# State-space scan block followed by a routed mixture-of-experts layer

A Trainium2 kernel in raw Bass, and a series of changes to it. Each change is traced through the code, then its result is given.

The kernel normalises, projects and convolves the input in 8 chunks, then runs a selective scan in 32 units per batch: PE replicates the two drive terms into `bank_d` and `bank_u`, ACT exponentiates `bank_d`, DVE forms `dbu` and scans into `hst`, and Pool or DVE multiplies by `crep` into `ch_`. PE sums the products into `bank_y` with `reduce`, and DVE adds the skip term, multiplies by the gate and adds PE's output projection to `acc`. Expert tiles are interleaved with the scan: SP loads rows and weights, PE, ACT and DVE compute 13 tiles for each of the first three batches, and in the last batch Pool gathers the results and DVE adds them to `acc`. Every engine runs its own in-order program over the same slot numbers. Counting semaphores order them, some of them started above zero by the `CREDITS` that SP adds at the beginning.

## The inputs

The reference program's inputs, by name, type and shape:

~~~text
L0_attn_x: float32 [4, 1024, 128]
L0_attn_in_proj_w: float32 [256, 128]
L0_attn_in_proj_b: float32 [256]
L0_attn_conv_w: float32 [128, 1, 4]
L0_attn_conv_b: float32 [128]
L0_attn_x_proj_w: float32 [96, 128]
L0_attn_x_proj_b: float32 [96]
L0_attn_dt_proj_w: float32 [128, 64]
L0_attn_dt_proj_b: float32 [128]
L0_attn_A_log: float32 [1, 16]
L0_attn_D_param: float32 [128]
L0_attn_out_proj_w: float32 [128, 128]
L0_attn_out_proj_b: float32 [128]
L0_attn_skip_proj_w: float32 [128, 128]
L0_attn_skip_proj_b: float32 [128]
L0_ffn_rms_w: float32 [128]
L0_ffn_gate_w: float32 [8, 128]
L0_ffn_W1: float32 [8, 128, 512]
L0_ffn_b1: float32 [8, 512]
L0_ffn_W2: float32 [8, 512, 128]
L0_ffn_b2: float32 [8, 128]
~~~

## The kernel

This version passes the check below. Parts that the changes do not touch are left out, as marked.

~~~python
from contextlib import ExitStack
import concourse.bass as bass
from concourse import mybir
F32 = mybir.dt.float32
BF16 = mybir.dt.bfloat16
I32 = mybir.dt.int32
ALU = mybir.AluOpType
ACT = mybir.ActivationFunctionType
AX_X = mybir.AxisListType.X
P = 128
B, T, D = 4, 1024, 128
N = 16
K = 4
R = 64
E, F = 8, 512
L = 512
HALVES = T // L
CH = B * HALVES
BPC = L // P
NB = CH * BPC
EC = P // N
UNITS = D // EC
UB = UNITS * HALVES
QUADS = 4
FC = F // P
TILES = NB + E - 1
TPB = TILES // (B - 1)
assert TPB * (B - 1) == TILES
LN_EPS, RMS_EPS = 1e-5, 1e-6
SOFTPLUS_CUT = 30.0
ROOT_MAGIC = float(0x5F3759DF)
RING_B, RING_P = 4, 8
GAT = 4 * F // P
AHEAD = 2
HEAD = 4
assert HEAD <= UNITS
DVE_P = {15, 31}
DVE_P_LAST = {15, 31, 14, 30, 5, 7, 9, 11, 13, 17, 19, 21, 23, 25, 27, 29}
assert all(w >= HEAD for w in DVE_P | DVE_P_LAST)
SLOT_HIDDEN = (4, 6, 8, 10, 12, 14, 17, 20, 22, 24, 26, 29, 32)
SLOT_DOWN = (7, 9, 11, 13, 15, 19, 21, 23, 25, 27, 30, 33, 35)
SLOT_TURN = (HEAD,) + SLOT_HIDDEN[:-1]
SLOT_GATE = SLOT_HIDDEN[1:] + (34,)
assert len(SLOT_HIDDEN) == len(SLOT_DOWN) == TPB and max(SLOT_DOWN) < UB + HEAD
def tiles_at(slots, b, w, first_one, last):
    if w < HEAD:
        return [] if first_one else [(b - 1, i) for i in range(TPB) if slots[i] == w + UB]
    return [] if last else [(b, i) for i in range(TPB) if slots[i] == w]
SLOT_HI, SLOT_REST, SLOT_MID, SLOT_LO, SLOT_STORE, SLOT_STACK = 0, 1, 3, 4, 6, 8
SLOT_B, SLOT_C = (4, 5), (5, 9)
SLOTS_SUM = (6, 11, 14)
SLOT_SUM_LAST, SLOT_PROJECT = 0, 2
def batches(engine, slot):
    for w in range(HEAD):
        slot(0, w, True, False)
    with engine.Fori(0, B - 1) as b:
        for w in range(HEAD, UB):
            slot(b, w, False, False)
        for w in range(HEAD):
            slot(b + 1, w, False, False)
    for w in range(HEAD, UB):
        slot(B - 1, w, False, True)
FIRST_GATHER, EXTRA_GATHER, GATHER_LAG = 5, 17, 5
def gathers(w):
    def until(v):
        return min(NB, sum(1 + (x in DVE_P_LAST and x >= EXTRA_GATHER) for x in range(FIRST_GATHER, v)))
    return list(range(until(w), until(w + 1)))
def combines(w):
    def until(v):
        return min(NB, sum(len(gathers(x)) for x in range(0, v - GATHER_LAG)))
    return list(range(until(w), until(w + 1)))
def before(units, w):
    return sum(1 for x in units if x < w)
def block_program(nc, x, w_in, w_x, w_dt, w_out, w_skip, w_gate, w_exp, b1b2, cols, out_b2,
                  ident_in, strict_in, sel_in, blocksel_in, red_in, first_in, tile_in, out):
    pool_units = [w for w in range(UB) if w not in DVE_P]
    pool_last = [w for w in range(UB) if w not in DVE_P_LAST]
    NP, ND = len(pool_units), len(DVE_P)
    with ExitStack() as ctx:
        def sb(name, shape, dt=F32):
            return ctx.enter_context(nc.sbuf_tensor(name, shape, dt))
        def sem(name):
            return ctx.enter_context(nc.semaphore(name))
        acc = sb("acc", [P, NB, D])
        dd = sb("dd", [P, CH, 2, L])
        xc = sb("xc", [P, CH, L])
        sres = sb("sres", [P, CH, L])
        hst = sb("hst", [P, UNITS, L])
        xr = hst[:, UNITS // 2:UNITS, :].rearrange("p u (j d) -> p (u j) d", d=D)
        dbu = sb("dbu", [P, RING_B, L])
        ch_ = sb("ch", [P, RING_P, L])
        brep = sb("brep", [P, HALVES, L])
        crep = sb("crep", [P, HALVES, L])
        parts = sb("parts", [P, 3, 2 * L], BF16)
        rest = sb("rest", [P, 2 * L])
        stack = sb("stack", [P, HALVES, 4, 2, L], BF16)
        y1 = sb("y1", [P, L])
        yg = sb("yg", [P, L])
        wst = sb("wst", [P, 2, 2 * F])
        b1st = sb("b1st", [3 * FC, 2, P], BF16)
        b2st = sb("b2st", [3, 2, D], BF16)
        blocksel = sb("blocksel", [3 * FC, F], BF16)
        xs = sb("xs", [P, 2, D])
        xsT = sb("xsT", [P, P])
        th = sb("th", [P, F])
        hid = sb("hid", [P, 2, F])
        ysb = sb("ysb", [P, 2, D])
        xin = [dbu[:, 0:2, :].rearrange("p a l -> p (a l)")[:, 0:L + K - 1],
               dbu[:, 2:4, :].rearrange("p a l -> p (a l)")[:, 0:L + K - 1]]
        xn = xr
        conv = [ch_[:, i, :] for i in range(2)]
        low = [ch_[0:R, 2 + i, :] for i in range(2)]
        gat = wst[:, :, :].rearrange("p s (j d) -> p (s j) d", d=D)
        ident = sb("ident", [P, P])
        strict = sb("strict", [P, P])
        ones = sb("ones", [P, P])
        sel = sb("sel", [P, P], BF16)
        red = sb("red", [P, 4, 32])
        win = sb("win", [P, 2 * D])
        wx = sb("wx", [P, R + 2 * P])
        wdt = sb("wdt", [R, D])
        wout = sb("wout", [P, D])
        wsg = sb("wsg", [P, D + E])
        col = sb("col", [P, 10 + K])
        lowb, rms, cw = col[0:R, 8:9], col[:, 9:10], col[:, 10:10 + K]
        ob = sb("ob", [2, D])
        bias_rep = sb("bias_rep", [P, D])
        nega = sb("nega", [P, 2])
        onesb = sb("onesb", [3, P], BF16)
        bb = wst[0:E, :, :].rearrange("p s f -> p (s f)")[:, 0:3 * (F + D)].rearrange("p (k f) -> p k f", k=3)
        bbp = crep[0:E, :, :].bitcast(BF16).rearrange("p h t -> p (h t)")[:, 0:3 * (F + D)].rearrange("p (k f) -> p k f", k=3)
        stats = sb("stats", [P, NB, 6])
        mv = sb("mv", [P, NB, 2])
        sm = sb("sm", [P, 12, NB])
        rt = hst[:, 2:5, :].rearrange("p u l -> p (u l)").rearrange("p (k e j) -> p k e j", k=6, e=E)
        first = sb("first", [P, E, NB])
        cnt = sb("cnt", [P, 6, E])
        cnti = sb("cnti", [P, E], I32)
        posi = sb("posi", [P, NB], I32)
        tilec = yg[0:1, 0:TILES * E].rearrange("p (t e) -> p t e", e=E)
        tcmp = y1[0:1, 0:TILES * E].rearrange("p (t e) -> p t e", e=E)
# ... lines 142 to 146 left out
        bank = [ctx.enter_context(nc.psum_tensor(f"bank{i}", [P, 512], F32)) for i in range(8)]
        bank_d, bank_u, bank_y, bank_h, bank_m, bank_f = bank[0:2], bank[2:4], bank[4], bank[5], bank[6], bank[7]
        rows_in = nc.dram_tensor("rows_in", [TILES * P, D], F32, kind="Internal").ap()
        rows_out = nc.dram_tensor("rows_out", [TILES * P, D], F32, kind="Internal").ap()
        bias_parts = nc.dram_tensor("bias_parts", [E, 3, F + D], BF16, kind="Internal").ap()
        part_rows = nc.dram_tensor("part_rows", [D, 3, 2, L], BF16, kind="Internal").ap()
# ... lines 153 to 164 left out
        parts_stored = sem("parts_stored")
        stack_in = sem("stack_in")
        out_stored = sem("out_stored")
        const_made = sem("const_made")
# ... lines 169 to 211 left out
        repu = sem("repu")
        exped = sem("exped")
        mulb = sem("mulb")
        scanned = sem("scanned")
        pool_p = sem("pool_p")
        dve_p = sem("dve_p")
        reduced = sem("reduced")
        y1_made = sem("y1_made")
        yg_made = sem("yg_made")
# ... lines 221 to 229 left out
        crep_ready = sem("crep_ready")
        xs_turned = sem("xs_turned")
        xs_copied = sem("xs_copied")
        hidden = sem("hidden")
        tanh_made = sem("tanh_made")
        gated = sem("gated")
        down = sem("down")
        ys_copied = sem("ys_copied")
        combined = sem("combined")
        GATE_CONSTS = [(ident, ident_in), (wsg[:, D:], w_gate), (col, cols)]
        PROJ_CONSTS = [(win, w_in), (wsg[:, 0:D], w_skip), (ob, out_b2)]
        CONSTS = [(bb[:, 0, :], b1b2), (wx, w_x), (wdt, w_dt), (wout, w_out), (strict, strict_in), (rest[:, 0:P], sel_in),
                  (rest[0:3 * FC, P:P + F], blocksel_in),
                  (red, red_in), (first, first_in), (tilec, tile_in)]
        x_blocks = x.rearrange("b (n p) d -> p (b n) d", p=P)
        out_blocks = out.rearrange("b (n p) d -> p (b n) d", p=P)
        BANKS, GROUPS, SLOTS = 2, 2, 2
        CREDITS = [(scanned, BANKS), (mulb, BANKS), (reduced, GROUPS), (down, SLOTS), (hidden, SLOTS), (xs_turned, SLOTS),
                   (gated, 1), (acc_added, 2),
                   (y1_made, 1), (ys_copied, 1), (pool_p, NP), (dve_p, ND), (ys_stored[0], 16), (ys_stored[1], 16)]
        def dd_of(c):
            if isinstance(c, int):
                return dd[:, c, :, :].rearrange("p w t -> p (w t)")
            return dd[:, bass.ds(c, 1), :, :].rearrange("p a w t -> p (a w t)")
        def row_of(tile, c):
            if isinstance(c, int):
                return tile[:, c, :]
            return tile[:, bass.ds(c, 1), :].rearrange("p a t -> p (a t)")
        def skip_banks(c):
            return (4, 7) if c % 2 else (2, 3)
        def blocks_of(c):
            if isinstance(c, int):
                return acc[:, BPC * c:BPC * c + BPC, :]
            return acc[:, bass.ds(c * BPC, BPC), :]
        block = ctx.enter_context(nc.Block())
        @block.sync
        def _(sp):
            for credited, n in CREDITS:
                sp.sem_inc(credited, n)
            for c in range(CH):
# ... lines 270 to 286 left out
            def store_parts(c):
                sp.wait_ge(lo_made, c + 1)
                if not (isinstance(c, int) and c == 0):
                    sp.wait_ge(repd, UNITS * (c - 1) + 1)
                    sp.wait_ge(repu, UNITS * (c - 1) + 1)
                sp.dma_start(part_rows.rearrange("d k w t -> d (k w t)"),
                             parts[:, :, :].rearrange("p k t -> p (k t)")).then_inc(parts_stored, 16)
            def load_stack(c, h):
                sp.wait_ge(parts_stored, 16 * (c + 1))
                for q in range(QUADS):
                    rows = part_rows[32 * q:32 * q + 32].rearrange("(m e) k w t -> (e k) m (w t)", m=4)
                    sp.dma_start(stack[32 * q:32 * q + 3 * EC, h, :, :, :].rearrange("p m w t -> p m (w t)"),
                                 rows).then_inc(stack_in, 16)
            store_parts(0)
            load_stack(0, 0)
# ... lines 302 to 305 left out
            def load_rows(b, i):
                t, s = b * TPB + i, i % 2
                sp.wait_ge(xs_turned, t + (1 if i else 2))
                sp.dma_start(xs[:, s, :], rows_in[bass.ds(t * P, P), :]).then_inc(tile_x_in[s], 16)
            def of_expert(b, i):
                e = sp.value_load(tei[0:1, bass.ds(b * TPB + i, 1)], min_val=0, max_val=E - 1)
                weights[i] = w_exp[bass.ds(e, 1)].rearrange("a p f -> p (a f)")
                biases[i] = bias_parts[bass.ds(e, 1)].rearrange("a k f -> k (a f)")
            def load_w1(b, i):
                t, s = b * TPB + i, i % 2
                of_expert(b, i)
                sp.wait_ge(hidden, t + (1 if i else 2))
                sp.dma_start(wst[:, s, 0:F], weights[i][:, 0:F]).then_inc(tile_w1_in[s], 16)
                sp.dma_start(b1st[:, s, :], biases[i][:, 0:F].rearrange("k (f p) -> k f p", p=P)).then_inc(tile_w1_in[s], 16)
            def load_w2(b, i):
                t, s = b * TPB + i, i % 2
                if i == 0:
                    of_expert(b, i)
                sp.wait_ge(down, t + (1 if i else 2))
                sp.dma_start(wst[:, s, F:], weights[i][:, F:]).then_inc(tile_w2_in[s], 16)
                sp.dma_start(b2st[:, s, :], biases[i][:, F:]).then_inc(tile_w2_in[s], 16)
            def store_rows(b, i):
                t, s = b * TPB + i, i % 2
                sp.wait_ge(ys_copied, t + 1 + 1)
                sp.dma_start(rows_out[bass.ds(t * P, P), :], ysb[:, s, :]).then_inc(ys_stored[s], 16)
            def store_late_rows(b):
                for i in range(TPB):
                    if SLOT_DOWN[i] + 1 >= UB:
                        store_rows(b, i)
            def start(b):
                load_rows(b, 0)
                load_w1(b, 0)
                load_rows(b, 1)
            def batch(b, last):
                for w in range(UB):
                    h, u = divmod(w, UNITS)
                    if not last:
                        for i in range(TPB):
                            if w == SLOT_HIDDEN[i] - 3 and i:
                                load_w1(b, i)
                                if i + 1 < TPB:
                                    load_rows(b, i + 1)
                            if w == min(SLOT_DOWN[i] - 3, UB - 1):
                                load_w2(b, i)
                            if w == SLOT_DOWN[i] + 1:
                                store_rows(b, i)
                    if not (last and h == HALVES - 1):
                        if u == SLOT_STORE:
                            store_parts(b * HALVES + h + 1)
                        if u == SLOT_STACK:
                            load_stack(b * HALVES + h + 1, (h + 1) % 2)
            start(0)
            with sp.Fori(0, B - 2) as b:
# ... lines 359 to 371 left out
        def _(pool):
# ... lines 373 to 380 left out
            def bias(n, ins):
                ins.then_inc(bsplit, 1)
                pool.wait_ge(bsplit, n)
# ... lines 384 to 402 left out
            def split_rest(c):
                pool.wait_ge(hi_made, c + 1)
                pool.tensor_tensor(rest[:, :], dd_of(c), parts[:, 0, :], ALU.subtract).then_inc(rest_made, 1)
            def split_lo(c):
                pool.wait_ge(mid_made, c + 1)
                pool.tensor_tensor(parts[:, 2, :], rest[:, :], parts[:, 1, :], ALU.subtract).then_inc(lo_made, 1)
            def slot(b, w, first_one, last):
                h, u = divmod(w, UNITS)
                c = b * HALVES + h
                more = not (last and h == HALVES - 1)
                if u == SLOT_REST and more:
                    split_rest(c + 1)
                if u == SLOT_LO and more:
                    split_lo(c + 1)
                if w in (pool_last if last else pool_units):
                    pool.wait_ge(scanned, b * UB + w + 1 + BANKS)
                    pool.wait_ge(crep_ready, c + 1)
                    pool.wait_ge(reduced, 4 * c + u // 4 - 1 + GROUPS)
                    pool.tensor_tensor(ch_[:, u % RING_P, :], hst[:, u, :], crep[:, h, :], ALU.mult).then_inc(pool_p, 1)
                if last:
                    if w == FIRST_GATHER:
                        for s in range(2):
                            pool.wait_ge(ys_stored[s], 16 * (((TPB + 1 - s) // 2) * (B - 1) + 1))
                    for j in gathers(w):
                        if j >= GAT:
                            pool.wait_ge(combined, j - GAT + 1)
                        pool.indirect_dma_start(out=gat[:, j % GAT, :], out_offset=None, in_=rows_out[:, :],
                                                in_offset=bass.IndirectOffsetOnAxis(ap=posi[:, j:j + 1], axis=0)
                                                ).then_inc(gathered[j % GAT], 16)
            batches(pool, slot)
        @block.scalar
        def _(act):
            def turned(c):
                act.wait_ge(xt_turned, c + 1)
                act.activation(dd[:, c, 1, :], bank[c % 2][:, :], ACT.Copy).then_inc(xt_copied, 1)
            def tap(c):
                act.wait_ge(inx_made, c + 1)
                if c >= 2:
                    act.wait_ge(conv_step, 3 * (c - 1))
                    act.wait_ge(pad_made, 1 + c // 2)
                act.activation(xin[c % 2][:, K - 1:], bank[5][:, :], ACT.Identity, bias=col[:, 0:1]).then_inc(xin_copied, 1)
                act.wait_ge(xin_copied, c + 1)
                if c >= 2:
                    act.wait_ge(xc_made, c - 1)
                act.activation(conv[c % 2], xin[c % 2][:, K - 1:], ACT.Identity, bias=col[:, 2:3],
                               scale=cw[:, K - 1:K]).then_inc(tap_made, 1)
            def gate(c):
                act.wait_ge(inres_made, c + 1)
                act.activation(sres[:, c, :], bank[6][:, :], ACT.Silu, bias=col[:, 1:2]).then_inc(sres_made, 1)
            def halves(c):
                tap(c)
                gate(c)
            def convolved(c):
                act.wait_ge(conv_step, 3 * (c + 1))
                act.activation(xc[:, c, :], conv[c % 2], ACT.Silu).then_inc(xc_made, 1)
            def before_softplus(c):
                act.wait_ge(dt_made, c + 1)
                act.activation(dd[:, c, 1, :], bank[c % 2][:, :], ACT.Identity, bias=col[:, 3:4]).then_inc(x_made, 1)
            def exponential(c):
                act.wait_ge(z_made, c + 1)
                act.activation(dd[:, c, 0, :], dd[:, c, 0, :], ACT.Exp).then_inc(e_made, 1)
            def logarithm(c):
                act.wait_ge(e_made, c + 1)
                act.activation(dd[:, c, 0, :], dd[:, c, 0, :], ACT.Ln, bias=1.0).then_inc(l_made, 1)
            def split_hi(c):
                act.wait_ge(du_made, (1 if c == 0 else CH) if isinstance(c, int) else CH)
                if not (isinstance(c, int) and c == 0):
                    act.wait_ge(parts_stored, 16 * c)
                act.activation(parts[:, 0, :], dd_of(c), ACT.Copy).then_inc(hi_made, 1)
            def split_mid(c):
                act.wait_ge(rest_made, c + 1)
                act.activation(parts[:, 1, :], rest[:, :], ACT.Copy).then_inc(mid_made, 1)
            def brep_copy(c, h):
                act.wait_ge(brep_mm, c + 1)
                if not (isinstance(c, int) and c == 0):
                    act.wait_ge(mulb, UNITS * (c - 1) + 1 + BANKS)
                act.activation(brep[:, h, :], bank_f[:, :], ACT.Identity, bias=col[:, 6:7]).then_inc(brep_ready, 1)
            def crep_copy(c, h):
                act.wait_ge(crep_mm, c + 1)
                if not (isinstance(c, int) and c == 0):
                    act.wait_ge(reduced, 4 * (c - 1) + GROUPS)
                act.activation(crep[:, h, :], bank_f[:, :], ACT.Identity, bias=col[:, 7:8]).then_inc(crep_ready, 1)
            turned(0)
# ... lines 486 to 495 left out
            act.wait_ge(route, 3)
            act.activation(rt[:, 1], rt[:, 0], ACT.Exp).then_inc(rexp_made, 1)
            act.activation(nega[:, 0:1], col[:, 5:6], ACT.Exp).then_inc(expa_made, 1)
            act.wait_ge(consts_in, 16 * len(CONSTS))
            act.activation(sel[:, :], rest[:, 0:P], ACT.Copy).then_inc(sel_made, 1)
# ... lines 501 to 519 left out
            exponential(1)
            exponential(2)
            for c in range(CH - 3, CH):
                before_softplus(c)
                exponential(c - 2)
            exponential(CH - 2)
            exponential(CH - 1)
            for c in range(1, CH):
                logarithm(c)
            brep_copy(0, 0)
            act.wait_ge(bias_stored, 16)
            crep_copy(0, 0)
            act.wait_ge(nega_made, 1)
            def decay(b, w):
                act.wait_ge(repd, b * UB + w + 1)
                act.activation(bank_d[w % 2][:, :], bank_d[w % 2][:, :], ACT.Exp, scale=nega[:, 1:2]).then_inc(exped, 1)
            decay(0, 0)
            decay(0, 1)
            def gain(b, i):
                act.wait_ge(xs_turned, b * TPB + i + 1 + SLOTS)
                act.activation(xsT[:, :], bank_m[:, 0:P], ACT.Copy, scale=rms).then_inc(xs_copied, 1)
            def half_tanh(b, i):
                t = b * TPB + i
                act.wait_ge(hidden, t + 1 + SLOTS)
                act.wait_ge(gated, t + 1)
                act.activation(th[:, :], bank_h[:, :], ACT.Tanh, scale=0.5).then_inc(tanh_made, 1)
            def copy_rows(b, i):
                t, s = b * TPB + i, i % 2
                act.wait_ge(down, t + 1 + SLOTS)
                act.wait_ge(ys_stored[s], 16 * (b * ((TPB + 1 - s) // 2) + i // 2 + 1))
                act.activation(ysb[:, s, :], bank_m[:, P:2 * P], ACT.Copy).then_inc(ys_copied, 1)
            def slot(b, w, first_one, last):
                h, u = divmod(w, UNITS)
                c = b * HALVES + h
                more = not (last and h == HALVES - 1)
                hn = (h + 1) % 2
                if w + AHEAD < UB:
                    decay(b, w + AHEAD)
                elif not last:
                    decay(b + 1, w + AHEAD - UB)
                turns = tiles_at(SLOT_TURN, b, w, first_one, last)
                for tile in turns[:1] if w == HEAD else []:
                    gain(*tile)
                for tile in tiles_at(SLOT_HIDDEN, b, w, first_one, last):
                    half_tanh(*tile)
                for tile in turns[1:] if w == HEAD else turns:
                    gain(*tile)
                for tile in tiles_at(SLOT_DOWN, b, w, first_one, last):
                    copy_rows(*tile)
                if more and u == SLOT_HI:
                    split_hi(c + 1)
                if more and u == SLOT_MID:
                    split_mid(c + 1)
                if more and u == SLOT_B[h]:
                    brep_copy(c + 1, hn)
                if more and u == SLOT_C[h]:
                    crep_copy(c + 1, hn)
            batches(act, slot)
        @block.vector
        def _(dve):
            steps = [0]
            def stat(ins):
                steps[0] += 1
                ins.then_inc(small, 1)
                dve.wait_ge(small, steps[0])
            dve.memset(xin[0][:, 0:K - 1], 0.0).then_inc(pad_made, 1)
            def inverse_root(value, result, tmp):
                stat(dve.tensor_scalar(result.bitcast(I32), value.bitcast(I32), 1, None, ALU.logical_shift_right))
                stat(dve.tensor_scalar(result.bitcast(I32), result.bitcast(I32), -1.0, ROOT_MAGIC, ALU.mult, ALU.add))
                for _ in range(3):
                    stat(dve.tensor_tensor(tmp, result, result, ALU.mult))
                    stat(dve.scalar_tensor_tensor(out=tmp, in0=tmp, scalar=-0.5, in1=value, op0=ALU.mult, op1=ALU.mult))
                    stat(dve.scalar_tensor_tensor(out=result, in0=tmp, scalar=1.5, in1=result, op0=ALU.add, op1=ALU.mult))
# ... lines 593 to 604 left out
            def normalise(c):
                for j in range(BPC):
                    n = BPC * c + j
                    dve.tensor_scalar(xn[:, n, :], acc[:, n, :], mv[:, n, 0:1], sm[:, 4, n:n + 1],
                                      ALU.subtract, ALU.mult).then_inc(xn_made, 1)
            def convolve(c):
                if c % 2:
                    dve.wait_ge(xin_copied, c)
                    dve.tensor_copy(xin[1][:, 0:K - 1], xin[0][:, L:L + K - 1]).then_inc(pad_made, 1)
                    dve.wait_ge(pad_made, 2 + c // 2)
                dve.wait_ge(tap_made, c + 1)
                for n, k in enumerate(range(K - 2, -1, -1)):
                    if n:
                        dve.wait_ge(conv_step, 3 * c + n)
                    dve.scalar_tensor_tensor(out=conv[c % 2], in0=xin[c % 2][:, k:k + L], scalar=cw[:, k:k + 1],
                                             in1=conv[c % 2], op0=ALU.mult, op1=ALU.add).then_inc(conv_step, 1)
            def add_skip_projection(c):
# ... lines 622 to 628 left out
            def low_copy(c):
                dve.wait_ge(low_made, c + 1)
                if c >= 2:
                    dve.wait_ge(dt_made, c - 1)
                dve.tensor_scalar(low[c % 2], bank[2 + c % 2][0:R, :], lowb, None, ALU.add).then_inc(low_copied, 1)
            def cut(c):
                dve.wait_ge(x_made, c + 1)
                dve.tensor_scalar(dd[:, c, 0, :], dd[:, c, 1, :], SOFTPLUS_CUT, None, ALU.min).then_inc(z_made, 1)
            def delta(c):
                dve.wait_ge(l_made, c + 1)
                dve.tensor_tensor(dd[:, c, 0, :], dd[:, c, 0, :], dd[:, c, 1, :], ALU.max).then_inc(delta_made, 1)
            def delta_u(c):
                dve.wait_ge(delta_made, c + 1)
                dve.tensor_tensor(dd[:, c, 1, :], dd[:, c, 0, :], xc[:, c, :], ALU.mult).then_inc(du_made, 1)
# ... lines 643 to 663 left out
            def step(ins):
                done[0] += 1
                ins.then_inc(route, 1)
                dve.wait_ge(route, done[0])
            def per_token(v):
                return v.unsqueeze(1).broadcast_to([P, E, NB])
            def by_token(v):
                return v.rearrange("p e j -> p j e")
# ... lines 672 to 697 left out
            dve.wait_ge(expa_made, 1)
            dve.tensor_scalar(nega[:, 1:2], nega[:, 0:1], -1.0, None, ALU.mult).then_inc(nega_made, 1)
            dve.wait_ge(rank_made, 1)
            within = bank[7][:, 0:E * NB].rearrange("p (e j) -> p e j", e=E)
# ... lines 702 to 727 left out
                cut(c - 2)
            cut(CH - 2)
            cut(CH - 1)
            for c in range(1, CH):
                delta(c)
                if c > 1:
                    delta_u(c - 1)
            delta_u(CH - 1)
            def drive(b, w):
                h, u = divmod(w, UNITS)
                dve.wait_ge(repu, b * UB + w + 1)
                dve.wait_ge(brep_ready, b * HALVES + h + 1)
                dve.tensor_tensor(dbu[:, w % RING_B, :], bank_u[w % 2][:, :], brep[:, h, :], ALU.mult).then_inc(mulb, 1)
            def scan(b, w, last):
                h, u = divmod(w, UNITS)
                dve.wait_ge(exped, b * UB + w + 1)
                dve.wait_ge(mulb, b * UB + w + 1 + BANKS)
                v, units_p, units_d = (w - UNITS, pool_last, DVE_P_LAST) if last and w >= UNITS else (w - UNITS, pool_units, DVE_P)
                back = 0 if v >= 0 else 1
                v %= UB
                if v in units_d:
                    dve.wait_ge(dve_p, (b - back) * ND + before(units_d, v) + 1 + ND)
                else:
                    dve.wait_ge(pool_p, (b - back) * NP + before(units_p, v) + 1 + NP)
                if w == UNITS // 2:
                    dve.wait_ge(scattered, 16 * NB)
                start = hst[:, u, L - 1:L] if h else 0.0
                dve.tensor_tensor_scan(hst[:, u, :], bank_d[w % 2][:, :], dbu[:, w % RING_B, :], start,
                                       ALU.mult, ALU.add).then_inc(scanned, 1)
            drive(0, 0)
            drive(0, 1)
            def combine(j):
                dve.wait_ge(gathered[j % GAT], 16 * (j // GAT + 1))
                dve.scalar_tensor_tensor(out=acc[:, j, :], in0=gat[:, j % GAT, :], scalar=score[:, j:j + 1],
                                         in1=acc[:, j, :], op0=ALU.mult, op1=ALU.add).then_inc(combined, 1)
            def add_skip(c):
                dve.wait_ge(reduced, 4 * (c + 1) + GROUPS)
                dve.scalar_tensor_tensor(out=y1[:, :], in0=row_of(xc, c), scalar=col[:, 4:5], in1=bank_y[:, :],
                                         op0=ALU.mult, op1=ALU.add).then_inc(y1_made, 1)
            def gate_sum(c):
                dve.wait_ge(y1_made, c + 1 + 1)
                dve.wait_ge(proj_made, c)
                dve.tensor_tensor(yg[:, :], y1[:, :], row_of(sres, c), ALU.mult).then_inc(yg_made, 1)
            def add_projection(c):
                dve.wait_ge(proj_made, c + 1)
                dve.tensor_tensor(blocks_of(c), blocks_of(c), bank_f[:, :].rearrange("p (j d) -> p j d", d=D),
                                  ALU.add).then_inc(acc_added, 1)
            def slot(b, w, first_one, last):
                h, u = divmod(w, UNITS)
                c = b * HALVES + h
                scan(b, w, last)
                ends = u < HEAD and not (first_one and h == 0)
                if ends and u == 2:
                    gate_sum(c - 1)
                for bt, i in tiles_at(SLOT_GATE, b, w, first_one, last):
                    t = bt * TPB + i
                    dve.wait_ge(tanh_made, t + 1)
                    dve.wait_ge(down, t + (1 if i else 2))
                    dve.scalar_tensor_tensor(out=hid[:, i % 2, :], in0=th[:, :], scalar=1.0, in1=bank_h[:, :],
                                             op0=ALU.add, op1=ALU.mult).then_inc(gated, 1)
                if w + AHEAD < UB:
                    drive(b, w + AHEAD)
                elif not last:
                    drive(b + 1, w + AHEAD - UB)
                if last:
                    for j in combines(w):
                        combine(j)
                if w in (DVE_P_LAST if last else DVE_P):
                    dve.wait_ge(scanned, b * UB + w + 1 + BANKS)
                    dve.wait_ge(crep_ready, c + 1)
                    dve.wait_ge(reduced, 4 * c + u // 4 - 1 + GROUPS)
                    dve.tensor_tensor(ch_[:, u % RING_P, :], hst[:, u, :], crep[:, h, :], ALU.mult).then_inc(dve_p, 1)
                if ends and u == 1:
                    add_skip(c - 1)
                if ends and u == 3:
                    add_projection(c - 1)
            batches(dve, slot)
            for w in range(UB, UB + GATHER_LAG + 1):
                for j in combines(w):
                    combine(j)
# ... lines 808 to 812 left out
        def _(pe):
            def turn(c):
                pe.wait_ge(xn_made, BPC * (c + 1))
                if c >= 2:
                    pe.wait_ge(xt_copied, c - 1)
                for j in range(BPC):
                    mm = pe.transpose(bank[c % 2][:, P * j:P * j + P], xn[:, BPC * c + j, :], ident[:, :])
                mm.then_inc(xt_turned, 1)
# ... lines 821 to 838 left out
            def low_rank(c):
                pe.wait_ge(xc_made, c + 1)
                if c == 0:
                    pe.wait_ge(skip_added, 2 * CH)
                if c >= 2:
                    pe.wait_ge(low_copied, c - 1)
                pe.matmul(bank[2 + c % 2][0:R, :], wx[:, 0:R], xc[:, c, :], start=True, stop=True).then_inc(low_made, 1)
            def delta_of_low(c):
                pe.wait_ge(low_copied, c + 1)
                if c >= 2:
                    pe.wait_ge(x_made, c - 1)
                pe.matmul(bank[c % 2][:, :], wdt[:, :], low[c % 2], start=True, stop=True).then_inc(dt_made, 1)
            def brep_matmul(c, h):
                if isinstance(c, int) and c == 0:
                    pe.wait_ge(routed, 1)
                else:
                    pe.wait_ge(crep_ready, c)
                    pe.wait_ge(acc_added, c + (SLOT_B[h] >= SLOT_PROJECT))
                pe.matmul(bank_f[:, :], wx[:, R:R + P], row_of(xc, c), start=True, stop=True).then_inc(brep_mm, 1)
            def crep_matmul(c, h):
                pe.wait_ge(brep_ready, c + 1)
                if SLOT_B[h] < SLOT_PROJECT <= SLOT_C[h] and not (isinstance(c, int) and c == 0):
                    pe.wait_ge(acc_added, c + 1)
                pe.matmul(bank_f[:, :], wx[:, R + P:R + 2 * P], row_of(xc, c), start=True, stop=True).then_inc(crep_mm, 1)
# ... lines 863 to 865 left out
            pe.wait_ge(const_made, 2)
            pe.matmul(bank[7][:, 0:D], ones[0:2, :], ob[:, :], start=True, stop=True).then_inc(bias_mm, 1)
            halves(0)
            turn(1)
# ... lines 870 to 887 left out
            one_hot = rt[:, 3].rearrange("p e j -> p (e j)")
            pe.matmul(bank[7][:, 0:E * NB], strict[:, :], one_hot, start=True, stop=True)
            pe.matmul(bank[7][:, E * NB:2 * E * NB], ones[:, :], one_hot, start=True, stop=True).then_inc(rank_made, 1)
            halves(5)
            low_rank(2)
            halves(6)
            delta_of_low(1)
            low_rank(3)
            halves(7)
            delta_of_low(2)
            low_rank(4)
            for c in range(CH - 3, CH):
                delta_of_low(c - 2)
                low_rank(c)
            delta_of_low(CH - 2)
            delta_of_low(CH - 1)
            brep_matmul(0, 0)
            crep_matmul(0, 0)
            def rep_u(b, w):
                h, u = divmod(w, UNITS)
                m, q = divmod(u, QUADS)
                if u == 0:
                    pe.wait_ge(stack_in, 16 * QUADS * (b * HALVES + h + 1))
                pe.wait_ge(mulb, b * UB + w - 1 + BANKS)
                rows = slice(32 * q, 32 * q + 3 * EC)
                pe.matmul(bank_u[w % 2][:, :], sel[rows, :], stack[rows, h, m, 1, :], start=True, stop=True,
                          tile_position=(32 * q, 0)).then_inc(repu, 1)
            def rep_d(b, w):
                h, u = divmod(w, UNITS)
                m, q = divmod(u, QUADS)
                pe.wait_ge(scanned, b * UB + w - 1 + BANKS)
                rows = slice(32 * q, 32 * q + 3 * EC)
                pe.matmul(bank_d[w % 2][:, :], sel[rows, :], stack[rows, h, m, 0, :], start=True, stop=True,
                          tile_position=(32 * q, 0)).then_inc(repd, 1)
            pe.wait_ge(low_copied, CH)
            pe.wait_ge(x_made, CH)
            pe.wait_ge(sel_made, 2)
            for w in range(AHEAD):
                rep_u(0, w)
                rep_d(0, w)
            rep_u(0, AHEAD)
            def reduce(b, h, m, last):
                c = b * HALVES + h
                end = h * UNITS + 4 * m + 4
                units_p, units_d = (pool_last, DVE_P_LAST) if last else (pool_units, DVE_P)
                pe.wait_ge(pool_p, b * NP + before(units_p, end) + NP)
                pe.wait_ge(dve_p, b * ND + before(units_d, end) + ND)
                if m == 0:
                    pe.wait_ge(y1_made, c + 1)
                for q in range(QUADS):
                    mm = pe.matmul(bank_y[32 * q:32 * q + 32, :], red[:, m, :], ch_[:, (4 * m + q) % RING_P, :],
                                   start=(m == 0), stop=(m == 3), tile_position=(0, 32 * q))
                mm.then_inc(reduced, 1)
            def project(c, with_b, with_c):
                pe.wait_ge(yg_made, c + 1)
                pe.wait_ge(brep_ready, with_b)
# ... lines 944 to 947 left out
            def turn_rows(b, i):
                t, s = b * TPB + i, i % 2
                pe.wait_ge(tile_x_in[s], 16 * (b * ((TPB + 1 - s) // 2) + i // 2 + 1))
                pe.wait_ge(ys_copied, t + 1 - min(i, 2))
                pe.transpose(bank_m[:, 0:P], xs[:, s, :], ident[:, :]).then_inc(xs_turned, 1)
            def make_hidden(b, i):
                t, s = b * TPB + i, i % 2
# ... lines 955 to 958 left out
                for f in range(FC):
                    mm = pe.matmul(bank_h[:, P * f:P * f + P], wst[:, s, P * f:P * f + P], xsT[:, :],
                                   start=False, stop=(f == FC - 1))
                mm.then_inc(hidden, 1)
            def make_down(b, i):
                t, s = b * TPB + i, i % 2
                pe.wait_ge(tile_w2_in[s], 32 * (b * ((TPB + 1 - s) // 2) + i // 2 + 1))
                pe.wait_ge(ys_copied, t + 1)
                pe.wait_ge(xs_copied, t + 1 + min(2, TPB - 1 - i))
                pe.wait_ge(gated, t + 1 + 1)
                pe.matmul(bank_m[:, P:2 * P], onesb[:, :], b2st[:, s, :], start=True, stop=False)
                for f in range(FC):
                    mm = pe.matmul(bank_m[:, P:2 * P], hid[:, s, P * f:P * f + P],
                                   wst[:, s, F + D * f:F + D * f + D], start=False, stop=(f == FC - 1))
                mm.then_inc(down, 1)
            def slot(b, w, first_one, last):
                h, u = divmod(w, UNITS)
                c = b * HALVES + h
                more = not (last and h == HALVES - 1)
                ends = u < HEAD and not (first_one and h == 0)
                for ahead, rep in ((AHEAD, rep_d), (AHEAD + 1, rep_u)):
                    if w + ahead < UB:
                        rep(b, w + ahead)
                    elif not last:
                        rep(b + 1, w + ahead - UB)
                if u in SLOTS_SUM:
                    reduce(b, h, SLOTS_SUM.index(u), last)
                if ends and u == SLOT_SUM_LAST:
                    if h:
                        reduce(b, h - 1, 3, last)
                    else:
                        reduce(b - 1, HALVES - 1, 3, last)
                if more and u == SLOT_B[h]:
                    brep_matmul(c + 1, h)
                if more and u == SLOT_C[h]:
                    crep_matmul(c + 1, h)
                if ends and u == SLOT_PROJECT:
                    project(c - 1, c + 1 + (more and SLOT_B[h] < SLOT_PROJECT), c + 1 + (more and SLOT_C[h] < SLOT_PROJECT))
                turns = tiles_at(SLOT_TURN, b, w, first_one, last)
                for tile in turns[:1] if w == HEAD else []:
                    turn_rows(*tile)
                for tile in tiles_at(SLOT_HIDDEN, b, w, first_one, last):
                    make_hidden(*tile)
                for tile in tiles_at(SLOT_DOWN, b, w, first_one, last):
                    make_down(*tile)
                for tile in turns[1:] if w == HEAD else turns:
                    turn_rows(*tile)
            batches(pe, slot)
            reduce(B - 1, HALVES - 1, 3, True)
            project(CH - 1, CH, CH)
def kernel(**inputs):
# ... lines 1010 to 1023 left out
    sel = np.zeros((P, P), np.float32)
    for q in range(QUADS):
        for e in range(EC):
            for k in range(3):
# ... lines 1028 to 1031 left out
    arrays = {
# ... lines 1033 to 1037 left out
        "out_b2": np.stack([at("out_proj_b"), at("skip_proj_b")]),
        "ident": np.eye(P, dtype=np.float32), "strict": np.triu(np.ones((P, P), np.float32), 1), "sel": sel,
        "blocksel": np.tile(np.repeat(np.eye(FC, dtype=np.float32), P, axis=1), (3, 1)), "red": red,
        "first": np.ascontiguousarray(np.broadcast_to((E - np.arange(E, dtype=np.float32))[None, :, None], (P, E, NB))),
# ... lines 1042 to 1045 left out
    args = [nc.dram_tensor(k, v.shape, mybir.dt.from_np(v.dtype), kind="ExternalInput").ap() for k, v in arrays.items()]
    args.append(nc.dram_tensor("out_0_dram", (B, T, D), F32, kind="ExternalOutput").ap())
# ... lines 1048 to 1051 left out
~~~

## The check

Each version is built for the chip and then run in the instruction-level simulator with its race detector on. The run must end, and the outputs must be finite and agree with the reference within bounds. A version can fail by a data race (a PSUM bank conflict among them), a semaphore race, a deadlock, NaN or inf, wrong values, a read of memory that it has not written, or a refusal by the build. The simulator fills memory that was never written with NaN and refuses most reads of bytes that still belong to an earlier tile.

## Change 1, to the kernel above

~~~diff
--- before.py
+++ after.py
@@ -29,7 +29,7 @@
 LN_EPS, RMS_EPS = 1e-5, 1e-6
 SOFTPLUS_CUT = 30.0
 ROOT_MAGIC = float(0x5F3759DF)
-RING_B, RING_P = 4, 8
+RING_A, RING_B, RING_P = 2, 4, 8
 GAT = 4 * F // P
 AHEAD = 2
 HEAD = 4
@@ -60,7 +60,7 @@
             slot(b + 1, w, False, False)
     for w in range(HEAD, UB):
         slot(B - 1, w, False, True)
-FIRST_GATHER, EXTRA_GATHER, GATHER_LAG = 5, 17, 5
+FIRST_GATHER, EXTRA_GATHER, GATHER_LAG = 6, 17, 3
 def gathers(w):
     def until(v):
         return min(NB, sum(1 + (x in DVE_P_LAST and x >= EXTRA_GATHER) for x in range(FIRST_GATHER, v)))
@@ -87,6 +87,7 @@
         sres = sb("sres", [P, CH, L])
         hst = sb("hst", [P, UNITS, L])
         xr = hst[:, UNITS // 2:UNITS, :].rearrange("p u (j d) -> p (u j) d", d=D)
+        da = sb("da", [P, RING_A, L])
         dbu = sb("dbu", [P, RING_B, L])
         ch_ = sb("ch", [P, RING_P, L])
         brep = sb("brep", [P, HALVES, L])
@@ -105,14 +106,13 @@
         th = sb("th", [P, F])
         hid = sb("hid", [P, 2, F])
         ysb = sb("ysb", [P, 2, D])
-        xin = [dbu[:, 0:2, :].rearrange("p a l -> p (a l)")[:, 0:L + K - 1],
-               dbu[:, 2:4, :].rearrange("p a l -> p (a l)")[:, 0:L + K - 1]]
+        xin = [hst[:, u:u + 2, :].rearrange("p a l -> p (a l)")[:, 0:L + K - 1] for u in (0, 5)]
         xn = xr
         conv = [ch_[:, i, :] for i in range(2)]
         low = [ch_[0:R, 2 + i, :] for i in range(2)]
         gat = wst[:, :, :].rearrange("p s (j d) -> p (s j) d", d=D)
         ident = sb("ident", [P, P])
-        strict = sb("strict", [P, P])
+        strict = ysb[:, 0, :]
         ones = sb("ones", [P, P])
         sel = sb("sel", [P, P], BF16)
         red = sb("red", [P, 4, 32])
@@ -123,7 +123,7 @@
         wsg = sb("wsg", [P, D + E])
         col = sb("col", [P, 10 + K])
         lowb, rms, cw = col[0:R, 8:9], col[:, 9:10], col[:, 10:10 + K]
-        ob = sb("ob", [2, D])
+        ob = ysb[0:2, 1, :]
         bias_rep = sb("bias_rep", [P, D])
         nega = sb("nega", [P, 2])
         onesb = sb("onesb", [3, P], BF16)
@@ -244,7 +244,7 @@
         x_blocks = x.rearrange("b (n p) d -> p (b n) d", p=P)
         out_blocks = out.rearrange("b (n p) d -> p (b n) d", p=P)
         BANKS, GROUPS, SLOTS = 2, 2, 2
-        CREDITS = [(scanned, BANKS), (mulb, BANKS), (reduced, GROUPS), (down, SLOTS), (hidden, SLOTS), (xs_turned, SLOTS),
+        CREDITS = [(scanned, BANKS), (exped, BANKS), (mulb, BANKS), (reduced, GROUPS), (down, SLOTS), (hidden, SLOTS), (xs_turned, SLOTS),
                    (gated, 1), (acc_added, 2),
                    (y1_made, 1), (ys_copied, 1), (pool_p, NP), (dve_p, ND), (ys_stored[0], 16), (ys_stored[1], 16)]
         def dd_of(c):
@@ -532,7 +532,8 @@
             act.wait_ge(nega_made, 1)
             def decay(b, w):
                 act.wait_ge(repd, b * UB + w + 1)
-                act.activation(bank_d[w % 2][:, :], bank_d[w % 2][:, :], ACT.Exp, scale=nega[:, 1:2]).then_inc(exped, 1)
+                act.wait_ge(scanned, b * UB + w - RING_A + 1 + BANKS)
+                act.activation(da[:, w % RING_A, :], bank_d[w % 2][:, :], ACT.Exp, scale=nega[:, 1:2]).then_inc(exped, 1)
             decay(0, 0)
             decay(0, 1)
             def gain(b, i):
@@ -740,7 +741,7 @@
                 dve.tensor_tensor(dbu[:, w % RING_B, :], bank_u[w % 2][:, :], brep[:, h, :], ALU.mult).then_inc(mulb, 1)
             def scan(b, w, last):
                 h, u = divmod(w, UNITS)
-                dve.wait_ge(exped, b * UB + w + 1)
+                dve.wait_ge(exped, b * UB + w + 1 + BANKS)
                 dve.wait_ge(mulb, b * UB + w + 1 + BANKS)
                 v, units_p, units_d = (w - UNITS, pool_last, DVE_P_LAST) if last and w >= UNITS else (w - UNITS, pool_units, DVE_P)
                 back = 0 if v >= 0 else 1
@@ -752,7 +753,7 @@
                 if w == UNITS // 2:
                     dve.wait_ge(scattered, 16 * NB)
                 start = hst[:, u, L - 1:L] if h else 0.0
-                dve.tensor_tensor_scan(hst[:, u, :], bank_d[w % 2][:, :], dbu[:, w % RING_B, :], start,
+                dve.tensor_tensor_scan(hst[:, u, :], da[:, w % RING_A, :], dbu[:, w % RING_B, :], start,
                                        ALU.mult, ALU.add).then_inc(scanned, 1)
             drive(0, 0)
             drive(0, 1)
@@ -906,8 +907,6 @@
             def rep_u(b, w):
                 h, u = divmod(w, UNITS)
                 m, q = divmod(u, QUADS)
-                if u == 0:
-                    pe.wait_ge(stack_in, 16 * QUADS * (b * HALVES + h + 1))
                 pe.wait_ge(mulb, b * UB + w - 1 + BANKS)
                 rows = slice(32 * q, 32 * q + 3 * EC)
                 pe.matmul(bank_u[w % 2][:, :], sel[rows, :], stack[rows, h, m, 1, :], start=True, stop=True,
@@ -915,17 +914,18 @@
             def rep_d(b, w):
                 h, u = divmod(w, UNITS)
                 m, q = divmod(u, QUADS)
-                pe.wait_ge(scanned, b * UB + w - 1 + BANKS)
+                if u == 0:
+                    pe.wait_ge(stack_in, 16 * QUADS * (b * HALVES + h + 1))
+                pe.wait_ge(exped, b * UB + w - 1 + BANKS)
                 rows = slice(32 * q, 32 * q + 3 * EC)
                 pe.matmul(bank_d[w % 2][:, :], sel[rows, :], stack[rows, h, m, 0, :], start=True, stop=True,
                           tile_position=(32 * q, 0)).then_inc(repd, 1)
             pe.wait_ge(low_copied, CH)
             pe.wait_ge(x_made, CH)
             pe.wait_ge(sel_made, 2)
-            for w in range(AHEAD):
+            for w in range(AHEAD + 1):
+                rep_d(0, w)
                 rep_u(0, w)
-                rep_d(0, w)
-            rep_u(0, AHEAD)
             def reduce(b, h, m, last):
                 c = b * HALVES + h
                 end = h * UNITS + 4 * m + 4
@@ -976,11 +976,11 @@
                 c = b * HALVES + h
                 more = not (last and h == HALVES - 1)
                 ends = u < HEAD and not (first_one and h == 0)
-                for ahead, rep in ((AHEAD, rep_d), (AHEAD + 1, rep_u)):
-                    if w + ahead < UB:
-                        rep(b, w + ahead)
+                for rep in (rep_d, rep_u):
+                    if w + AHEAD + 1 < UB:
+                        rep(b, w + AHEAD + 1)
                     elif not last:
-                        rep(b + 1, w + ahead - UB)
+                        rep(b + 1, w + AHEAD + 1 - UB)
                 if u in SLOTS_SUM:
                     reduce(b, h, SLOTS_SUM.index(u), last)
                 if ends and u == SLOT_SUM_LAST:
~~~

This change has `decay` write a new SBUF ring `da` that `scan` reads, runs `rep_d` further ahead on `exped`, places `xin` in `hst` and `strict` and `ob` in `ysb`, and retimes the gathers. Two things are to be checked: whether the `exped` and `scanned` waits order every reuse of `da` and `bank_d`, and whether each aliased view is dead before its host is overwritten.

Let g be `b * UB + w`. `CREDITS` starts `scanned` and `exped` at 2, and ScalarE and VectorE queues are strict FIFO (the Trainium skill, "PSUM — Partial Sum Buffer"). `decay` g overwrites the `da` slot that `scan` g-2 reads; it asks `scanned` for g+1, which is g-1 scans, 0 to g-2. `scan` g asks `exped` for g+3, so decays 0 to g are done. `rep_d` g overwrites the bank that `decay` g-2 reads and asks `exped` for g+1, so decays 0 to g-2 are done. The first two `rep_d` and `decay` calls pass on credits; the third `rep_d` needs only `decay` 0.

`xin` takes `hst` units 0, 1, 5 and 6; `rt` has 2 to 4, `xr` 8 to 15. Every `rep_u` and `rep_d` follows `pe.wait_ge(x_made, CH)`, reached through `dt_made`, `low_copied`, `low_made` and `xc_made` from `conv_step` of all 8 chunks, so `xin` is dead before the first `scan`.

`copy_rows` writes `ysb` after `down`. The matmuls reading `strict` and `ob` precede every `make_down` on PE, where matmuls complete in program order (the Trainium skill, "TensorE: Matmul & The Clock Gate"). The `stack_in` wait moves to `rep_d`, which now stands ahead of `rep_u` of the same unit. `gathered` and `combined` still order each gather with its `combine`: the gather of j = 16, in Pool slot 20, needs the `combine` of j = 0, which DVE issues in slot 9.

Verdict: it passes the check.

Result: the version passed the check.

## Change 2, to the kernel above

~~~diff
--- before.py
+++ after.py
@@ -48,7 +48,7 @@
     return [] if last else [(b, i) for i in range(TPB) if slots[i] == w]
 SLOT_HI, SLOT_REST, SLOT_MID, SLOT_LO, SLOT_STORE, SLOT_STACK = 0, 1, 3, 4, 6, 8
 SLOT_B, SLOT_C = (4, 5), (5, 9)
-SLOTS_SUM = (6, 11, 14)
+SLOTS_SUM = (6, 10, 14)
 SLOT_SUM_LAST, SLOT_PROJECT = 0, 2
 def batches(engine, slot):
     for w in range(HEAD):
~~~

This change moves the second `reduce` of each half from slot 11 to slot 10. Two things are to be checked: whether the `pool_p` and `dve_p` waits in `reduce` still cover every `ch_` product it reads, and whether everything those products wait for can complete without an instruction that PE issues after this `reduce`.

The second `reduce` has m = 1. Its `end` is h * 16 + 8, and it reads `ch_` slots 4 to 7, the products of units 4 to 7 of the half. For b = 0, h = 0 it asks `pool_p` for 8 + 30 against 30 credits, and `dve_p` for 0 + 2 against 2. In the last batch the same half splits into 6 Pool products and 2 DVE products, units 5 and 7. `before` depends on `end` and not on the slot, so all products read are covered.

Those products ask `reduced` for 4c + 2, which is 2 credits and the 4c groups of earlier chunks; the last of them is issued in slot 0. `crep_ready` c+1 comes from a `crep_matmul` of the previous half or the prologue.

`scan` of unit 7 needs `rep_u` from slot 4 and `rep_d` from slot 5. Ahead of the `reduce`, slot 10 issues `rep_d` for unit 12, whose `scanned` wait already requires scans through unit 10. Gathers through slot 23 reach j = 22 and ask `combined` for 7, met in DVE slot 16. Nothing awaited lies later on PE.

Verdict: it passes the check.

Result: the version passed the check.

## Change 3, on top of change 1

~~~diff
--- before.py
+++ after.py
@@ -48,7 +48,7 @@
     return [] if last else [(b, i) for i in range(TPB) if slots[i] == w]
 SLOT_HI, SLOT_REST, SLOT_MID, SLOT_LO, SLOT_STORE, SLOT_STACK = 0, 1, 3, 4, 6, 8
 SLOT_B, SLOT_C = (4, 5), (5, 9)
-SLOTS_SUM = (6, 11, 14)
+SLOTS_SUM = (6, 11, 13)
 SLOT_SUM_LAST, SLOT_PROJECT = 0, 2
 def batches(engine, slot):
     for w in range(HEAD):
@@ -60,7 +60,7 @@
             slot(b + 1, w, False, False)
     for w in range(HEAD, UB):
         slot(B - 1, w, False, True)
-FIRST_GATHER, EXTRA_GATHER, GATHER_LAG = 6, 17, 3
+FIRST_GATHER, EXTRA_GATHER, GATHER_LAG = 5, 17, 5
 def gathers(w):
     def until(v):
         return min(NB, sum(1 + (x in DVE_P_LAST and x >= EXTRA_GATHER) for x in range(FIRST_GATHER, v)))
@@ -244,7 +244,7 @@
         x_blocks = x.rearrange("b (n p) d -> p (b n) d", p=P)
         out_blocks = out.rearrange("b (n p) d -> p (b n) d", p=P)
         BANKS, GROUPS, SLOTS = 2, 2, 2
-        CREDITS = [(scanned, BANKS), (exped, BANKS), (mulb, BANKS), (reduced, GROUPS), (down, SLOTS), (hidden, SLOTS), (xs_turned, SLOTS),
+        CREDITS = [(scanned, BANKS), (mulb, BANKS), (reduced, GROUPS), (down, SLOTS), (hidden, SLOTS), (xs_turned, SLOTS),
                    (gated, 1), (acc_added, 2),
                    (y1_made, 1), (ys_copied, 1), (pool_p, NP), (dve_p, ND), (ys_stored[0], 16), (ys_stored[1], 16)]
         def dd_of(c):
~~~

This change moves the third `reduce` of each half to slot 13, sets `FIRST_GATHER` to 5 and `GATHER_LAG` to 5, and takes `exped` out of `CREDITS`. Two things are to be checked: whether the products that `reduce` waits for at slot 13 can complete without later PE work, and whether the first `exped` waits in `rep_d` and `scan` can be met by the increments that precede them.

The third `reduce` has m = 2 and reads the products of units 8 to 11. They ask `reduced` for 4c + 3, which is 2 credits and 4c + 1 groups, and the group m = 0 is issued in slot 6. `scan` of unit 11 needs `rep_d` and `rep_u` of unit 11, both issued `AHEAD + 1` units early, in slot 8. All of that precedes slot 13 on PE, so this place holds.

Without its entry in `CREDITS`, `exped` starts at 0 and rises with `decay`. The prologue loop `for w in range(AHEAD + 1):` begins with `rep_d(0, 0)`, which asks `exped` for 0 - 1 + 2 = 1. The first `decay(0, 0)` on ACT asks `repd` for 1, and `rep_d(0, 0)` is what would raise it. PE waits for ACT and ACT for PE.

`rep_u(0, 0)` stands behind it, so DVE stays in `drive(0, 0)` on `repu`, and Pool waits for a third `scanned`. A second circle exists: `scan(0, 0)` asks `exped` for 3, needing `decay` 2, which asks `scanned` for 3 and so needs that scan. It is not reached, since `drive(0, 0)` stands before it. The kernel cannot end.

Verdict: it deadlocks.

Result: the version deadlocked.

~~~text
DeadlockException: Deadlock detected!
simulate(): machine quiescent with 33 timeline(s) still parked — deadlock:
  core 0 I-1469: parked on SemWait { wait: SyncWait { sync_type: semaphore, id: 188, ant_name: Some("scanned"), wait_mode: sem_ge_imm, wait_value: Some(3), wait_reg: None }, receive_overhead_ns: 8 }
  core 0 I-2065: parked on SemWait { wait: SyncWait { sync_type: semaphore, id: 184, ant_name: Some("repd"), wait_mode: sem_ge_imm, wait_value: Some(1), wait_reg: None }, receive_overhead_ns: 4 }
  core 0 I-3045: parked on SemWait { wait: SyncWait { sync_type: semaphore, id: 185, ant_name: Some("repu"), wait_mode: sem_ge_imm, wait_value: Some(1), wait_reg: None }, receive_overhead_ns: 11 }
[cut]
~~~

## Change 4, to the kernel above

~~~diff
--- before.py
+++ after.py
@@ -60,7 +60,7 @@
             slot(b + 1, w, False, False)
     for w in range(HEAD, UB):
         slot(B - 1, w, False, True)
-FIRST_GATHER, EXTRA_GATHER, GATHER_LAG = 5, 17, 5
+FIRST_GATHER, EXTRA_GATHER, GATHER_LAG = 6, 17, 3
 def gathers(w):
     def until(v):
         return min(NB, sum(1 + (x in DVE_P_LAST and x >= EXTRA_GATHER) for x in range(FIRST_GATHER, v)))
@@ -915,7 +915,9 @@
             def rep_d(b, w):
                 h, u = divmod(w, UNITS)
                 m, q = divmod(u, QUADS)
-                pe.wait_ge(scanned, b * UB + w - 1 + BANKS)
+                if u == 0:
+                    pe.wait_ge(stack_in, 16 * QUADS * (b * HALVES + h + 1))
+                pe.wait_ge(exped, b * UB + w - 1 + BANKS)
                 rows = slice(32 * q, 32 * q + 3 * EC)
                 pe.matmul(bank_d[w % 2][:, :], sel[rows, :], stack[rows, h, m, 0, :], start=True, stop=True,
                           tile_position=(32 * q, 0)).then_inc(repd, 1)
~~~

This change makes `rep_d` wait on `exped` instead of `scanned`, adds a `stack_in` wait to it, and starts the gathers one slot later with a lag of 3. Two things are to be checked: whether the first `rep_d` wait on `exped` can be met before any `decay` has run, and whether `scan` has read a `bank_d` bank before `rep_d` rewrites it.

`CREDITS` in this kernel lists `scanned`, `mulb`, `reduced` and others, but not `exped`, which therefore starts at 0 and rises by one per `decay`. The prologue issues `rep_u(0, 0)`, which passes on the 2 credits of `mulb`, and then `rep_d(0, 0)`. That call asks `exped` for 0 - 1 + 2 = 1.

The first increment belongs to `decay(0, 0)` on ACT, which first waits for `repd` at 1. The only matmul that can raise `repd` to 1 is the one in `rep_d(0, 0)`, now blocked. PE waits for ACT, and ACT waits for PE. DVE finishes `drive(0, 0)` and stops in `drive(0, 1)`, because the second `rep_u` is behind the blocked matmul; Pool stops on the third `scanned`.

`scan(b, w)` reads `bank_d[w % 2]` after `decay` has rewritten it in place. The removed wait proved scans through w-2. The new count reports decays, and the preceding `rep_u(b, w)` proves only drives through w-2, which DVE issues after `scan` w-4. The rewrite is a second, unordered fault, but it needs a third `rep_d`, and the first never runs.

Verdict: it deadlocks.

Result: the version deadlocked.

~~~text
DeadlockException: Deadlock detected!
simulate(): machine quiescent with 32 timeline(s) still parked — deadlock:
  core 0 I-1469: parked on SemWait { wait: SyncWait { sync_type: semaphore, id: 188, ant_name: Some("scanned"), wait_mode: sem_ge_imm, wait_value: Some(3), wait_reg: None }, receive_overhead_ns: 8 }
  core 0 I-2065: parked on SemWait { wait: SyncWait { sync_type: semaphore, id: 184, ant_name: Some("repd"), wait_mode: sem_ge_imm, wait_value: Some(1), wait_reg: None }, receive_overhead_ns: 8 }
  core 0 I-2067: parked on DeviceAcquire { device: Engine { engine: Activation, component: WAIT_STAGE }, role: OTHER, parts: DeviceParts { mask: 65535, mode: 0 } }
  core 0 I-2069: parked on DeviceAcquire { device: Engine { engine: Activation, component: WAIT_STAGE }, role: OTHER, parts: DeviceParts { mask: 65535, mode: 0 } }
[cut]
~~~

## Change 5, to the kernel above

~~~diff
--- before.py
+++ after.py
@@ -60,7 +60,7 @@
             slot(b + 1, w, False, False)
     for w in range(HEAD, UB):
         slot(B - 1, w, False, True)
-FIRST_GATHER, EXTRA_GATHER, GATHER_LAG = 5, 17, 5
+FIRST_GATHER, EXTRA_GATHER, GATHER_LAG = 6, 17, 3
 def gathers(w):
     def until(v):
         return min(NB, sum(1 + (x in DVE_P_LAST and x >= EXTRA_GATHER) for x in range(FIRST_GATHER, v)))
@@ -915,17 +915,18 @@
             def rep_d(b, w):
                 h, u = divmod(w, UNITS)
                 m, q = divmod(u, QUADS)
-                pe.wait_ge(scanned, b * UB + w - 1 + BANKS)
+                if u == 0:
+                    pe.wait_ge(stack_in, 16 * QUADS * (b * HALVES + h + 1))
+                pe.wait_ge(exped, b * UB + w - 1 + BANKS)
                 rows = slice(32 * q, 32 * q + 3 * EC)
                 pe.matmul(bank_d[w % 2][:, :], sel[rows, :], stack[rows, h, m, 0, :], start=True, stop=True,
                           tile_position=(32 * q, 0)).then_inc(repd, 1)
             pe.wait_ge(low_copied, CH)
             pe.wait_ge(x_made, CH)
             pe.wait_ge(sel_made, 2)
-            for w in range(AHEAD):
+            for w in range(AHEAD + 1):
+                rep_d(0, w)
                 rep_u(0, w)
-                rep_d(0, w)
-            rep_u(0, AHEAD)
             def reduce(b, h, m, last):
                 c = b * HALVES + h
                 end = h * UNITS + 4 * m + 4
@@ -976,11 +977,11 @@
                 c = b * HALVES + h
                 more = not (last and h == HALVES - 1)
                 ends = u < HEAD and not (first_one and h == 0)
-                for ahead, rep in ((AHEAD, rep_d), (AHEAD + 1, rep_u)):
-                    if w + ahead < UB:
-                        rep(b, w + ahead)
+                for rep in (rep_d, rep_u):
+                    if w + AHEAD + 1 < UB:
+                        rep(b, w + AHEAD + 1)
                     elif not last:
-                        rep(b + 1, w + ahead - UB)
+                        rep(b + 1, w + AHEAD + 1 - UB)
                 if u in SLOTS_SUM:
                     reduce(b, h, SLOTS_SUM.index(u), last)
                 if ends and u == SLOT_SUM_LAST:
~~~

This change issues `rep_d` before `rep_u`, both `AHEAD + 1` units ahead, makes `rep_d` wait on `stack_in` and `exped` instead of `scanned`, and retimes the gathers. Two things are to be checked: whether `scan` has finished with a `bank_d` bank before `rep_d` overwrites it, and whether the `exped` count that the first `rep_d` requires is reachable at that point.

In this kernel `decay` writes its result back into `bank_d[w % 2]`, and `scan` reads it there. Unit 2 reuses the bank of unit 0. The removed wait asked `scanned` for w + 1, which is 2 credits and scans 0 to w-2. The new wait counts `exped`, which ACT raises before the scan of that unit may start. The `rep_u` ahead of `rep_d` w on PE proves drives through w-3 only, issued after `scan` w-5. So `scan` w-2 is not ordered before the rewrite: a fault, first able to act at `rep_d(0, 2)`.

`exped` has no entry in `CREDITS`, so it starts at 0. The prologue now opens with `rep_d(0, 0)`, which asks for 0 - 1 + 2 = 1. `decay(0, 0)` would supply that 1, but it waits for `repd` at 1, and `repd` is raised by the matmul in `rep_d(0, 0)` itself.

PE and ACT thus hold each other. `rep_u(0, 0)` follows on PE, so `repu` stays 0, `drive(0, 0)` blocks DVE, and no scan gives Pool its third `scanned`. All four engines stop before any bank is reused.

Verdict: it deadlocks.

Result: the version deadlocked.

~~~text
DeadlockException: Deadlock detected!
simulate(): machine quiescent with 10 timeline(s) still parked — deadlock:
  Core 0: ACT waits for PE, PE waits for ACT.
  The program has branches, so an instruction said to be still to come may never run.
  Core 0: ACT is stuck at I-2065 (Activation, kernel.py:535): repd (Sem184) is 0 and must be >= 1. PE I-4071 (Matmult, kernel.py:922) would add 1, but PE is stuck at it; 63 more instructions would add to it.
  Core 0: PE is stuck at I-4071 (Matmult, kernel.py:922): exped (Sem186) is 0 and must be >= 1. ACT I-2065 (Activation, kernel.py:535) would add 1, but ACT is stuck at it; 63 more instructions would add to it.
[cut]
~~~
